# A change to a kernel

A Trainium2 kernel in raw Bass. Each change is traced through the code before it is run; then its result is given, and at the end why.

## The inputs

The reference program's inputs, by name, type and shape:

~~~text
x: float32 [3125, 256]
src: int32 [50000]
dst: int32 [50000]
edge_type_64: int32 [50000]
L0_gnn_fc1_w: float32 [256, 256]
L0_gnn_attn_l1: float32 [8, 32]
L0_gnn_attn_r1: float32 [8, 32]
L0_gnn_bias1: float32 [256]
L0_gnn_fc2_w: float32 [256, 256]
L0_gnn_attn_l2: float32 [1, 256]
L0_gnn_attn_r2: float32 [1, 256]
L0_gnn_bias2: float32 [256]
L0_gnn_wb0: float32 [256, 256]
L0_gnn_bb0: float32 [256]
L0_gnn_wb1: float32 [256, 512]
L0_gnn_bb1: float32 [256]
L1_gnn_query_emb: float32 [256]
L1_gnn_Wq: float32 [256, 256]
L1_gnn_bq: float32 [256]
L1_gnn_Wk: float32 [256, 256]
L1_gnn_bk: float32 [256]
L1_gnn_Wv: float32 [256, 256]
L1_gnn_bv: float32 [256]
L1_gnn_rel_w: float32 [64, 64]
L1_gnn_Wo: float32 [256, 256]
L1_gnn_bo: float32 [256]
L1_gnn_gamma: float32 [256]
L1_gnn_beta: float32 [256]
~~~

## The kernel

This version passes the check below. Parts that the changes do not touch are left out, as marked.

~~~python
import numpy as np
import concourse.bass as bass
from concourse import mybir
from contextlib import ExitStack
F32 = mybir.dt.float32
I32 = mybir.dt.int32
I16 = mybir.dt.int16
BF16 = mybir.dt.bfloat16
ALU = mybir.AluOpType
ACT = mybir.ActivationFunctionType
AX = mybir.AxisListType
P = 128
N, E, D, R = 3125, 50000, 256, 64
BLOCKS = -(-N // P)
NP = BLOCKS * P
TILES = -(-E // P)
TCH = -(-TILES // P)
GROUP = 8
SLOTS = 4
STEP = GROUP * SLOTS
ITEMS = -(-(TILES + BLOCKS - 1) // STEP) * STEP
GROUPS = ITEMS // GROUP
TURNS = ITEMS // STEP
ICH = -(-ITEMS // P)
LAST = ITEMS - (ICH - 1) * P
H1, H2, H3 = 8, 1, 4
# ... lines 27 to 33 stand in the diff
AW = DEG + 1
EPS = 1e-5
class Count:
    def __init__(self, sem):
        self.sem, self.n, self.turn, self.per, self.at = sem, 0, None, 0, 0
    def enter(self, turn, per):
        self.turn, self.per, self.at = turn, per, self.n
    def leave(self, turns):
        assert self.n - self.at == self.per, (self.n - self.at, self.per)
        self.n = self.at + self.per * turns
        self.turn = None
    def add(self, k=1):
        self.n += k
    def value(self):
        return self.n if self.turn is None else self.turn * self.per + self.n
def graph_layers(nc, a, out):
    ctx = ExitStack()
    with ctx:
        def sb(name, shape, dt=F32):
            return ctx.enter_context(nc.sbuf_tensor(name, shape, dt))
        def sem(name):
            return ctx.enter_context(nc.semaphore(name))
# ... lines 56 to 62 left out
        sorted_d = dram("sorted_edges", (TILES * P, ROW), I32)
        rows_d = {k: dram("rows_" + k, (ITEMS, P), I16 if k == "dst" else BF16) for k in row_names}
        ident = sb("ident", [P, P])
        below = sb("below", [P, P])
        before_edge = sb("before_edge", [P, P])
        ones = sb("ones", [P, P])
        iota_free = sb("iota_free", [P, ITEMS])
        part_no = sb("part_no", [P, 1])
        tile_no = sb("tile_no", [P, TCH])
        eps_col = sb("eps_col", [P, 1])
        src_i = sb("src_i", [P, ITEMS], I32)
        src_hi = sb("src_hi", [P, ITEMS])
        block_dst = sb("block_dst", [P, ITEMS])
        block_i = sb("block_i", [P, ITEMS], I32)
        el = sb("el", [P, BLOCKS * H1])
        er = sb("er", [P, BLOCKS, H1])
        deg = sb("deg", [P, BLOCKS])
# ... lines 80 to 86 stand in the diff
        def by_item(heads):
            return scores[:, 0:ITEMS * heads].rearrange("p (h i) -> p i h", h=heads)
# ... lines 89 to 95 stand in the diff
        bias_row = sb("bias_row", [1, 3 * D])
        bias_parts = sb("bias_parts", [3, 3 * D], BF16)
        ones_parts = sb("ones_parts", [3, P], BF16)
        bias_all = sb("bias_all", [P, 2, D])
        rel_sb = sb("rel_sb", [R, R])
        bias1_col = sb("bias1_col", [P, 2])
        query_col = sb("query_col", [P, 2])
        chunk_row = w_a[0:1].rearrange("p k n -> p (k n)").rearrange("p (r c) -> p r c", r=12)
        chunk_col = sb("chunk_col", [P, 4])
        ARENA = 10900
        arena = sb("arena", [P, ARENA])
        def views(*sizes):
            got, at = [], 0
            for n in sizes:
                got.append(arena[:, at:at + n])
                at += n
            assert at <= ARENA
            return got
        ps = ctx.enter_context(nc.psum_tensor("ps", [P, 8, 512], F32))
# ... lines 115 to 138 left out
        onehot_t = v[1].bitcast(BF16).rearrange("p (s a e) -> p s a e", s=2, a=2)
        hi_onehot = v[2].rearrange("p (s g d) -> p s g d", s=2, g=GROUP)
        product = v[3].rearrange("p (s g d) -> p s g d", s=2, g=GROUP)
# ... lines 142 to 166 left out
        sort_row_used = [sem(f"sort_row_used{k}") for k in range(2)]
# ... lines 168 to 175 left out
        phase = {k: sem("stage_done_" + k) for k in ["pe", "act", "dve", "sp"]}
        dve_step, act_step, pool_step = sem("dve_step"), sem("act_step"), sem("pool_step")
# ... lines 178 to 183 left out
        out_made = sem("output_rows_made")
        node_mm = sem("node_products_made")
        node_dve = sem("node_products_read_dve")
        node_act = sem("node_products_read_act")
# ... lines 188 to 197 stand in the diff
        score_read = [sem(f"score_products_read{s}") for s in range(2)]
        pair_mm = sem("pair_products_made")
        pair_read = sem("pair_products_read")
        seg_in = sem("segment_rows_loaded")
# ... lines 202 to 207 left out
        weighted_made = sem("weighted_rows_made")
        sum_mm = sem("sums_made")
        sum_added = sem("sums_added")
        block = ctx.enter_context(nc.Block())
        STAGES = ["items", "node1", "score1", "soft1", "sum1", "node2", "score2", "soft2", "sum2",
                  "node3", "score3", "soft3", "sum3", "final"]
        def begin(eng, name, others):
            k = STAGES.index(name)
            for o in others:
                if k:
                    eng.wait_ge(phase[o], k)
        def pipeline(fori, steps, chain=None, per_block=0):
# ... lines 220 to 232 left out
            with fori(0, BTURNS - 1) as t:
                if chain:
                    chain.enter(t, UB * per_block)
                for j in range(UB):
                    iteration(t + 1, j, False)
                if chain:
                    chain.leave(BTURNS - 1)
            for j in range(lags):
                iteration(BTURNS, j, True)
        def early(t, j, k):
            return isinstance(t, int) and t * UB + j < k
        def nth_block(t, j, stage_no, off):
            return t * UB + (j + off + stage_no * BLOCKS)
        def product_bank(j):
# ... lines 247 to 252 stand in the diff
        def nth(u, s):
            return u * (SLOTS // 2) + s // 2
        HALF = GROUPS // 2
        @block.sync
        def _(sp):
            def end():
                sp.sem_inc(phase["sp"], 1)
# ... lines 260 to 280 left out
            with sp.If(unsorted != 0):
                sp.wait_ge(sort_done, 1)
                with nc.allow_non_contiguous_dma(reason="only for edges out of order"):
                    for k, name in enumerate(["src", "dst", "edge_type_64"]):
                        w = a[name][0:full * P].rearrange("(t e) -> e t", e=P)
                        sp.dma_start(sort_cols[:, k, 0:full], w).then_inc(sort_cols_in, 16)
                        w = a[name][full * P:E].rearrange("(e t) -> e t", t=1)
# ... lines 288 to 294 stand in the diff
                row = a["dst"][full * P:E]
                sp.dma_start(sort_row_i[:, 0, 0:tail], row.partition_broadcast(P)).then_inc(sort_row_in[0], 16)
                sp.wait_ge(sort_done, 3)
                for c in range(TCH):
# ... lines 299 to 305 left out
            sp.dma_start(bias_all[:, 1, :], a["bb0"].broadcast_to([P, D])).then_inc(weights_in[0], 16)
# ... lines 307 to 314 left out
            def load_xt(stage_no):
                def go(t, j):
                    if not early(t, j, UB):
                        sp.wait_ge(node_mm, nth_block(t, j, stage_no, 1 - UB))
                    sp.dma_start(x_t[:, j], x_t_d[:, :, bass.ds((t * UB + j) * P, P)]).then_inc(x_loaded[j], 16)
                return go
            def load_x(t, j):
                if not early(t, j, UB):
                    sp.wait_ge(x_used, nth_block(t, j, 0, 1 - UB))
                sp.dma_start(x_n[:, j], a["x"][bass.ds((t * UB + j) * P, P), :]).then_inc(x_loaded[j], 16)
            def load_v(t, j):
                if not early(t, j, UB):
                    sp.wait_ge(x_used, nth_block(t, j, 1, 1 - UB))
                sp.dma_start(stage[:, j, 1], tab_v[bass.ds((t * UB + j) * P, P), :]).then_inc(x_loaded[j], 16)
            def store(stage_no, *tables):
                def go(t, j):
                    sp.wait_ge(node_act, nth_block(t, j, stage_no, 1))
                    for k, table in enumerate(tables):
                        sp.dma_start(table[bass.ds((t * UB + j) * P, P), :], stage[:, j, k]).then_inc(node_stored[j], 16)
# ... lines 334 to 338 left out
            for k, name in enumerate(["attn_l1", "attn_r1"]):
                sp.dma_start(attn[:, k, :], a[name].broadcast_to([P, D])).then_inc(weights_in[0], 16)
            pipeline(nc.sync.Fori, [(0, load_xt(0)), (4, store(0, tab_feat1))])
            stored(BTURNS)
            end()
            def score_rows(layer, name, first):
                begin(sp, name, ["dve", "pe", "act"])
# ... lines 346 to 352 stand in the diff
                end()
            def seg_rows(name, heads, chunks):
                begin(sp, name, ["dve", "pe", "act"])
# ... lines 356 to 361 left out
            seg_rows("soft1", H1, P // H1)
# ... lines 363 to 368 left out
            sp.dma_start(bias_all[:, 1, :], a["bb1"].broadcast_to([P, D])).then_inc(weights_in[1], 16)
            sp.dma_start(bias1_col[:], a["bias1"]).then_inc(weights_in[1], 16)
            for k, name in enumerate(["attn_l2", "attn_r2"]):
                sp.dma_start(attn[:, k, :], a[name].broadcast_to([P, D])).then_inc(weights_in[1], 16)
# ... lines 373 to 384 left out
            sp.dma_start(bias_all[:, 0, :], a["bias2"].broadcast_to([P, D])).then_inc(weights_in[2], 16)
# ... lines 386 to 400 left out
            for k, name in enumerate(["gamma", "beta"]):
                sp.dma_start(bias_all[:, k, :], a[name].broadcast_to([P, D])).then_inc(weights_in[3], 16)
# ... lines 403 to 405 left out
            def store_out(t, j):
                sp.wait_ge(out_made, nth_block(t, j, 0, 1))
                last = isinstance(t, int) and t * UB + j == BLOCKS - 1
                m = N - (BLOCKS - 1) * P if last else P
                sp.dma_start(out[bass.ds((t * UB + j) * P, m), :], stage[0:m, j, 0]).then_inc(node_stored[j], 16)
            pipeline(nc.sync.Fori, [(0, load_v), (5, store_out)])
            stored(5 * BTURNS)
        @block.gpsimd
        def _(pool):
            step = Count(pool_step)
            def did(ins):
                ins.then_inc(pool_step, 1)
                step.add()
                pool.wait_ge(pool_step, step.value())
            did(nc.gpsimd.memset(tiles_i[:, :, TCH - 1, :], 0))
# ... lines 421 to 426 stand in the diff
            did(nc.gpsimd.memset(ident[:], 0.0))
            nc.gpsimd.affine_select(out=ident[:], in_=ident[:], compare_op=ALU.not_equal, fill=1.0, base=0,
                                    pattern=[[1, P]], channel_multiplier=-1)
# ... lines 430 to 439 left out
            pool.sem_inc(consts, 1)
            pool.wait_ge(order_known, 1)
            unsorted = pool.value_load(order_flag[0:1, 0:1], min_val=0, max_val=1)
            with pool.If(unsorted != 0):
# ... lines 444 to 446 left out
                with nc.gpsimd.Fori(0, TILES) as t:
                    pool.wait_ge(sort_scattered, t * 16)
                    nc.gpsimd.tensor_copy(sort_record[:, 0:4], sort_cols[:, :, bass.ds(t, 1)]).then_inc(sort_copied, 1)
                    pool.wait_ge(sort_copied, t + 2)
                    pool.sem_inc(sort_ready, 1)
                    nc.gpsimd.indirect_dma_start(
                        sorted_d, bass.IndirectOffsetOnAxis(ap=sort_record[:, 3:4], axis=0), sort_record, None,
# ... lines 454 to 475 stand in the diff
            gathers(3, tab_v, "node3")
        @block.tensor
        def _(pe):
            def end():
                pe.sem_inc(phase["pe"], 1)
# ... lines 481 to 487 left out
            for k in range(5):
                for c in range(TCH):
                    lhs = tiles_f[:, k, c, :] if k < 3 else ones[:]
                    rhs = bsel[:, c, :] if k == 3 else sel[:, c, :]
                    last = nc.tensor.matmul(ps[:, k, 0:ITEMS], lhs, rhs, start=c == 0, stop=c == TCH - 1)
            last.then_inc(edge_pe, 1)
            pe.wait_ge(edge_dve, 3)
            for k in range(4):
                w = item_f[:, k, :] if k != 1 else block_dst[:]
                for c in range(ICH):
                    m = P if c < ICH - 1 else LAST
                    last = nc.tensor.transpose(ps[0:m, k, c * P:(c + 1) * P], w[:, c * P:c * P + m], ident[:])
            last.then_inc(edge_pe, 1)
# ... lines 501 to 508 left out
            def terms(lhs, j):
                for k in range(2):
                    last = nc.tensor.matmul(ps[:, 3 + j, 256:272], lhs[:, j, k, :],
                                            w_el[:, k].rearrange("p a h -> p (a h)"), start=k == 0, stop=k == 1)
                return last
# ... lines 514 to 520 left out
            pipeline(nc.tensor.Fori, [(0, node1_products)])
            pe.wait_ge(node_mm, BLOCKS)
            end()
            regs = [pe.alloc_register(f"pe_block{g}") for g in range(GROUP)]
            def blocks(u, s):
                pe.load(regs, block_i[0:1, bass.ds(u * STEP + s * GROUP, GROUP)])
                return [pe.snap(r, min_val=0, max_val=BLOCKS - 1) for r in regs]
# ... lines 528 to 548 stand in the diff
                end()
            def pair_scores(layer, name):
                begin(pe, name, ["dve", "act", "sp"])
# ... lines 552 to 558 stand in the diff
                            for k in range(3):
                                part = query_parts[:, k, bass.ds(bs[g], 1), :].rearrange("p a d -> p (a d)")
                                nc.tensor.matmul(ps[:, g, 0:D], onehot_t[:, s % 2, 1, e], part,
                                                 start=k == 0, stop=k == 2)
                            for k in range(3):
                                last = nc.tensor.matmul(ps[:, g, D:D + R], onehot_t[0:R, s % 2, 0, e],
                                                        rel_parts[:, k, :], start=k == 0, stop=k == 2)
                            last.then_inc(pair_mm, 1)
                pe.wait_ge(pair_mm, ITEMS)
                end()
            def soft(n, name, heads, chunks):
# ... lines 570 to 572 left out
                for j in range(each):
                    last = nc.tensor.transpose(ps[0:m, j // 4, j % 4 * P:(j % 4 + 1) * P],
                                               scores[:, j:ITEMS * heads:each], ident[:])
                last.then_inc(seg_t, 1)
                pe.wait_ge(seg_dve, 3 * n + 1)
                for k in range(4):
                    last = nc.tensor.matmul(ps[0:1, 0, k * P:k * P + m], chunk_col[0:m, k:k + 1], ident[0:m, 0:m],
                                            start=True, stop=True)
                last.then_inc(seg_small, 1)
                pe.wait_ge(seg_dve, 3 * n + 2)
                for k in range(2):
                    last = nc.tensor.matmul(ps[0:m, 1, k:k + 1], chunk_row[:, 8 + k, 0:m], ones[0:1, 0:1],
                                            start=True, stop=True)
                last.then_inc(seg_small, 1)
                pe.wait_ge(seg_exp, n + 1)
                for j in range(each):
                    last = nc.tensor.transpose(ps[:, j // 4, j % 4 * m:(j % 4 + 1) * m],
                                               seg[1][0:m, j * P:(j + 1) * P], ident[0:m, 0:m])
                last.then_inc(seg_back, 1)
                pe.wait_ge(seg_back, n + 1)
                end()
            def sums(n, name, heads, width):
                begin(pe, name, ["dve", "act"])
                with nc.tensor.Fori(0, TURNS) as u:
                    for s in range(SLOTS):
                        pe.wait_ge(weighted_made, u * SLOTS + (s + 1 + n * GROUPS))
                        for g in range(GROUP):
                            pe.wait_ge(sum_added, u * STEP + (s * GROUP + g + 1 + n * (ITEMS + GROUP)))
                            nc.tensor.matmul(ps[:, g, 0:width], onehot[:, s % 2, g, :], weighted[:, s % 2, g, 0:width],
                                             start=True, stop=True).then_inc(sum_mm, 1)
                pe.wait_ge(sum_mm, (n + 1) * ITEMS)
                end()
            def transposes(before):
                def go(t, j):
                    pe.wait_ge(h_made, nth_block(t, j, before, 1))
                    for k in range(2):
                        last = nc.tensor.transpose(ps[:, 3 + j, k * P:(k + 1) * P], h_n[:, j, k * P:(k + 1) * P], ident[:])
                    last.then_inc(t_made, 1)
# ... lines 611 to 617 left out
            def node2_products(t, j):
                bank = product_bank(j)
# ... lines 620 to 628 left out
            pe.wait_ge(node_mm, 2 * BLOCKS)
# ... lines 630 to 636 left out
            def node3_products(t, j):
                pe.wait_ge(ht_copied, nth_block(t, j, 1, 1))
                products_free(t, j, 2)
                for at, w0, w1 in ((ps[:, product_bank(j), :], 0, 2 * D), (ps[:, 3 + j, D:2 * D], 2 * D, 3 * D)):
                    for k in range(2):
                        nc.tensor.matmul(at, h_t[:, j, k, :], w_a[:, k, w0:w1], start=k == 0, stop=False)
                    last = nc.tensor.matmul(at, ones_parts[:], bias_parts[:, w0:w1], start=False, stop=True)
                last.then_inc(node_mm, 1)
            pipeline(nc.tensor.Fori, [(0, transposes(1)), (1, node3_products)])
            pe.wait_ge(node_mm, 3 * BLOCKS)
# ... lines 647 to 653 left out
            def final_products(t, j):
                at = ps[:, product_bank(j), 0:D]
# ... lines 656 to 659 left out
                nc.tensor.matmul(at, ones_parts[:], bias_parts[:, 0:D], start=False, stop=True).then_inc(node_mm, 1)
            pipeline(nc.tensor.Fori, [(0, transposes(2)), (1, final_products)])
        @block.scalar
        def _(act):
            step = Count(act_step)
            def did(ins):
                ins.then_inc(act_step, 1)
                step.add()
                act.wait_ge(act_step, step.value())
            def end():
                act.sem_inc(phase["act"], 1)
# ... lines 671 to 674 left out
            def copy_transposes(before, bias=None, func=ACT.Identity, keep=False):
                def go(t, j):
# ... lines 677 to 681 left out
                    if bias is None:
                        last = nc.scalar.copy(h_t[:, j], ps[:, 3 + j, 0:D].rearrange("p (k n) -> p k n", k=2))
                    else:
                        for k in range(2):
                            last = nc.scalar.activation(h_t[:, j, k], ps[:, 3 + j, k * P:(k + 1) * P], func,
                                                        bias=bias[:, k:k + 1])
                    last.then_inc(ht_copied, 1)
                return go
            def gat_copies(stage_no, heads):
                def go(t, j):
# ... lines 692 to 694 left out
                    got = ps[:, 3 + j, 256:272].rearrange("p (a h) -> p a h", a=2)
                    el_v = el[:, 0:BLOCKS * heads].rearrange("p (b h) -> p b h", h=heads)
                    nc.scalar.copy(block_of(el_v, t, j), got[:, 0:1, 0:heads])
                    nc.scalar.copy(block_of(er, t, j)[:, :, 0:heads], got[:, 1:2, 0:heads]).then_inc(node_act, 1)
                return go
            def soft(n, name, heads, chunks):
# ... lines 701 to 703 left out
                for bank in range(-(-each // 4)):
                    k = min(4, each - 4 * bank) * P
                    last = nc.scalar.copy(seg[1][0:m, 4 * bank * P:4 * bank * P + k], ps[0:m, bank, 0:k])
                last.then_inc(seg_copied, 1)
# ... lines 708 to 711 left out
                for bank in range(-(-each // 4)):
                    k = min(4, each - 4 * bank)
                    last = nc.scalar.copy(view[:, 4 * bank:4 * bank + k],
# ... lines 715 to 717 left out
            def deviation(before, at):
                def go(t, j):
                    act.wait_ge(variance[at], nth_block(t, j, before, 1))
                    nc.scalar.activation(small[:, j, 16 * at + 8:16 * at + 9], small[:, j, 16 * at + 7:16 * at + 8],
                                         ACT.Sqrt, bias=eps_col[:]).then_inc(deviated[at], 1)
# ... lines 723 to 725 left out
            act.wait_ge(node_act, BLOCKS)
# ... lines 727 to 733 left out
            act.wait_ge(node_act, 2 * BLOCKS)
# ... lines 735 to 749 left out
            act.wait_ge(node_act, 3 * BLOCKS)
# ... lines 751 to 757 left out
        def _(dve):
            step = Count(dve_step)
            vec = nc.vector
            def did(ins):
                ins.then_inc(dve_step, 1)
                step.add()
                dve.wait_ge(dve_step, step.value())
            def end():
                dve.sem_inc(phase["dve"], 1)
            def signal(sem):
                dve.sem_inc(sem, 1)
# ... lines 769 to 886 left out
            def residual(stage_no):
                def go(t, j):
                    dve.wait_ge(node_act, nth_block(t, j, stage_no, 1))
                    vec.tensor_tensor(block_of(base, t, j), ps[:, product_bank(j), D:2 * D].unsqueeze(1),
                                      bias_all[:, 1:2, :], ALU.add).then_inc(node_dve, 1)
                return go
            pipeline(vec.Fori, [(0, residual(0))])
            dve.wait_ge(node_dve, BLOCKS)
            end()
            def split(parts, value, rest, factor=1.0):
                did(vec.tensor_scalar(rest, value, factor, None, ALU.mult))
                for k in range(3):
                    did(vec.tensor_scalar(parts[k], rest, 1.0, None, ALU.mult))
                    if k < 2:
                        did(vec.tensor_tensor(rest, rest, parts[k], ALU.subtract))
            def onehots(layer, u, s, used=None):
                z = s % 2
                dve.wait_ge(bcast_in[z], nth(u, s) * 32 + 32 * (layer * HALF + 1))
                vec.tensor_scalar(onehot_t[:, z], bcast[:, z], part_no[:], None,
                                  ALU.is_equal).then_inc(onehot_made[z], 1)
            def gat_scores(layer, name, heads):
                begin(dve, name, ["pe", "act"])
# ... lines 909 to 915 stand in the diff
                        z = s % 2
                        first = u * STEP + s * GROUP
                        if not (ends and s == SLOTS - 1):
                            onehots(layer, u + (s + 1) // SLOTS, (s + 1) % SLOTS)
                        hot = hi_onehot[:, z, :, 0:BLOCKS]
                        did(vec.tensor_tensor(
# ... lines 922 to 944 stand in the diff
                did(vec.memset(chunk_col[:, 0:1], 0.0))
                end()
            def pair_scores(layer, name):
                begin(dve, name, ["pe", "act"])
                split([rel_parts[:, k] for k in range(3)], rel_sb[:], rel_sb[:])
                dve.sem_inc(pair_read, GROUP)
                onehots(layer, 0, 0)
                def turn(u, ends):
                    for s in range(SLOTS):
# ... lines 954 to 960 stand in the diff
                            did(vec.tensor_tensor(key, rows[:, s, g, :].rearrange("p (h d) -> p h d", h=H3),
                                                  ps[:, g, D:D + R].unsqueeze(1).broadcast_to([P, H3, R]), ALU.add))
                            vec.tensor_tensor(product[:, z, g, 0:D], product[:, z, g, 0:D],
                                              ps[:, g, 0:D], ALU.mult).then_inc(pair_read, 1)
                        dve.wait_ge(pair_read, u * STEP + (s + 2) * GROUP)
                        signal(slot_used[s])
                        did(vec.tensor_reduce(by_item(H3)[:, bass.ds(u * STEP + s * GROUP, GROUP), :],
                                              product[:, z, :, 0:D].rearrange("p i (h d) -> p i h d", h=H3),
                                              AX.X, ALU.add))
                with vec.Fori(0, TURNS - 1) as u:
                    step.enter(u, SLOTS * (GROUP + 1))
                    turn(u, False)
                    step.leave(TURNS - 1)
                turn(TURNS - 1, True)
                end()
            def soft(n, name, heads, chunks, rows_before):
# ... lines 977 to 1012 left out
                for k in range(2):
                    did(vec.tensor_scalar(gap[:, 0:L], dst[:, 0:L], chunk_col[0:m, 2 + k:3 + k], -BIG,
                                          ALU.not_equal, ALU.mult))
                    did(vec.scalar_tensor_tensor(top[:, 0:L], gap[:, 0:L], chunk_col[0:m, k:k + 1], top[:, 0:L],
                                                 ALU.add, ALU.max))
                did(vec.tensor_tensor(score[:, 0:L], score[:, 0:L], top[:, 0:L], ALU.subtract))
                signal(seg_dve)
                end()
# ... lines 1021 to 1063 stand in the diff
                did(vec.tensor_scalar(inv_sum[:, :, 0:heads], acc[:, :, D:D + heads], 0.5, None, ALU.max))
                did(vec.reciprocal(inv_sum[:, :, 0:heads], inv_sum[:, :, 0:heads]))
                did(vec.tensor_scalar(inv_deg, deg[:], 1.0, None, ALU.max))
                did(vec.reciprocal(inv_deg, inv_deg))
            def mean_rows(t, j, heads):
                did(vec.tensor_tensor(h_n[:, j].rearrange("p (h d) -> p h d", h=heads),
                                      block_of(acc, t, j)[:, 0, 0:D].rearrange("p (h d) -> p h d", h=heads),
                                      block_of(inv_sum, t, j)[:, 0, 0:heads].unsqueeze(2).broadcast_to(
                                          [P, heads, D // heads]), ALU.mult))
# ... lines 1073 to 1075 left out
            def statistics(t, j, row, at):
                did(vec.bn_stats(small[:, j, 16 * at:16 * at + 6], row))
                signal(stats_made)
                vec.bn_aggr(small[:, j, 16 * at + 6:16 * at + 8], small[:, j, 16 * at:16 * at + 6]).then_inc(variance[at], 1)
            def inverse_deviation(t, j, before, at):
                dve.wait_ge(deviated[at], nth_block(t, j, before, 1))
                got = small[:, j, 16 * at + 9:16 * at + 10]
# ... lines 1083 to 1091 left out
            def node2_rows(t, j):
                slot_free(t, j, 0)
                mean_rows(t, j, H1)
                vec.scalar_tensor_tensor(h_n[:, j], block_of(base, t, j)[:, 0], inv_deg[:, bass.ds(t * UB + j, 1)],
                                         h_n[:, j], ALU.mult, ALU.add).then_inc(h_made, 1)
            pipeline(vec.Fori, [(0, node2_rows), (2, residual(1))], step, 1)
            dve.wait_ge(node_dve, 2 * BLOCKS)
# ... lines 1099 to 1119 left out
            def node3_norm(t, j):
                mean, inv = inverse_deviation(t, j, 0, 0)
                vec.tensor_scalar(h_n[:, j], h_n[:, j], mean, inv, ALU.subtract, ALU.mult).then_inc(h_made, 1)
            def query_copies(t, j):
                dve.wait_ge(node_act, nth_block(t, j, 2, 1))
                factor = float(R) ** -0.5
                got, rest = ps[:, product_bank(j), 0:D], tmp_n[:, j]
# ... lines 1127 to 1133 left out
            dve.wait_ge(node_dve, 3 * BLOCKS)
# ... lines 1135 to 1145 left out
            def final_rows(t, j):
# ... lines 1147 to 1149 left out
                vec.scalar_tensor_tensor(h_n[:, j], stage[:, j, 1, :], inv_deg[:, bass.ds(t * UB + j, 1)],
                                         h_n[:, j], ALU.mult, ALU.add).then_inc(h_made, 1)
# ... lines 1152 to 1166 left out
            def outer_norm(t, j):
                mean, inv = inverse_deviation(t, j, 0, 1)
                dve.wait_ge(node_stored[j], t * 16 + 16 * 4 * BTURNS)
                vec.tensor_scalar(stage[:, j, 0, :], tmp_n[:, j], mean, inv, ALU.subtract,
                                  ALU.mult).then_inc(out_made, 1)
# ... lines 1172 to 1201 left out
~~~

## The check

Each version is built for the chip and then run in the instruction-level simulator with its race detector on. The run must end, and the outputs must be finite and agree with the reference within bounds. A version can fail by a data race, a semaphore race, a deadlock, NaN or inf, wrong values, a read of memory that it has not written, or a refusal by the build. The simulator fills memory that was never written with NaN and refuses most reads of bytes that still belong to an earlier tile.

## Change 1, to the kernel above

~~~diff
--- before.py
+++ after.py
@@ -27,7 +27,9 @@
 UB = 5
 PIECE = 23
 ROW = 16
+RINGS = [2 * SLOTS, 2 * SLOTS, SLOTS, SLOTS]
 BTURNS = BLOCKS // UB
+PICKS = BLOCKS + 3
 BIG = 1.0e30
 PAD_DST = NP - 1
 DEG = D + H1
@@ -80,7 +82,7 @@
         acc = sb("acc", [P, BLOCKS, AW])
         base = sb("base", [P, BLOCKS, D])
         el_parts = sb("el_parts", [P, 3, BLOCKS * H1], BF16)
-        er_parts = sb("er_parts", [P, 3, BLOCKS, H1], BF16)
+        er_parts = sb("er_parts", [P, BLOCKS * 3 * H1], BF16)
         rel_parts = sb("rel_parts", [R, 3, R], BF16)
         query_parts = sb("query_parts", [P, 3, BLOCKS, D], BF16)
         scores = sb("scores", [P, ITEMS * H1])
@@ -89,7 +91,10 @@
         rows = sb("rows", [P, SLOTS, GROUP, D])
         bias_split = rows[0:1, 0].rearrange("p g d -> p (g d)").bitcast(BF16)[:, 0:3 * 3 * D].rearrange(
             "p (k d) -> p k d", k=3)
-        index_slot = sb("index_slot", [P, SLOTS, GROUP], I32)
+        more_rows = query_parts[:].rearrange("p k b d -> p (k b d)").bitcast(F32)[:, 0:SLOTS * GROUP * D].rearrange(
+            "p (s g d) -> p s g d", s=SLOTS, g=GROUP)
+        row_slots = [rows[:, s] for s in range(SLOTS)] + [more_rows[:, s] for s in range(SLOTS)]
+        index_slot = sb("index_slot", [P, 2 * SLOTS, GROUP], I32)
         w_a = sb("w_a", [P, 2, 3 * D])
         w_b = sb("w_b", [P, 2, D])
         w_el = sb("w_el", [P, 2, 2, H1])
@@ -188,10 +193,10 @@
         node_stored = [sem(f"node_rows_stored{j}") for j in range(UB)]
         variance = [sem(f"variance_made{k}") for k in range(2)]
         deviated = [sem(f"deviation_made{k}") for k in range(2)]
-        gathered = [sem(f"rows_gathered{s}") for s in range(SLOTS)]
+        gathered = [sem(f"rows_gathered{s}") for s in range(2 * SLOTS)]
         slot_claimed = sem("rows_slot_claimed")
         stats_made = sem("row_statistics_made")
-        slot_used = [sem(f"rows_used{s}") for s in range(SLOTS)]
+        slot_used = [sem(f"rows_used{s}") for s in range(2 * SLOTS)]
         bcast_in = [sem(f"item_rows_broadcast{s}") for s in range(2)]
         onehot_made = [sem(f"onehot_made{s}") for s in range(2)]
         score_mm = [sem(f"score_products_made{s}") for s in range(2)]
@@ -247,6 +252,8 @@
             return (0, 1, 2, 0, 1)[j]
         def block_of(buf, t, j):
             return buf[:, bass.ds(t * UB + j, 1)]
+        def uses(n, s):
+            return sum((GROUPS - 1 - s) // ring + 1 for ring in RINGS[0:n] if s < ring)
         x_t_d = a["x_t"].rearrange("(k p) n -> p k n", k=2)
         def halves(w):
             return w.rearrange("(k p) n -> p k n", k=2)
@@ -288,7 +295,7 @@
                         sp.dma_start(sort_cols[0:tail, k, full:full + 1], w).then_inc(sort_cols_in, 16)
                 with nc.sync.Fori(0, full // 2) as t:
                     for k in range(2):
-                        sp.wait_ge(sort_row_used[k], t)
+                        sp.wait_ge(sort_row_used[k], t + 1)
                         row = a["dst"][bass.ds(t * (2 * P) + k * P, P)]
                         sp.dma_start(sort_row_i[:, k], row.partition_broadcast(P)).then_inc(sort_row_in[k], 16)
                 sp.wait_ge(sort_done, 2)
@@ -346,7 +353,7 @@
                 flat = [rows_d[x].rearrange("i e -> (i e)") for x in (first, "block_dst")]
                 with nc.sync.Fori(0, TURNS) as u:
                     for s in range(SLOTS):
-                        sp.wait_ge(onehot_made[s % 2], nth(u, s) + layer * HALF)
+                        sp.wait_ge(onehot_made[s % 2], nth(u, s) + (layer * HALF + 1))
                         for k in range(2):
                             row = flat[k][bass.ds(u * (STEP * P) + s * GROUP * P, GROUP * P)]
                             sp.dma_start(bcast[:, s % 2, k], row.partition_broadcast(P)).then_inc(bcast_in[s % 2], 16)
@@ -421,6 +428,8 @@
             did(nc.gpsimd.memset(tiles_i[:, 1, TCH - 1, :], PAD_DST))
             did(nc.gpsimd.memset(next_i[:, TCH - 1, :], PAD_DST))
             pool.sem_inc(consts, 1)
+            for credit in slot_used + onehot_made + score_read + sort_row_used:
+                pool.sem_inc(credit, 1)
             nc.gpsimd.memset(ones[:], 1.0)
             nc.gpsimd.memset(eps_col[:], EPS)
             nc.gpsimd.memset(ones_parts[:], 1.0)
@@ -454,22 +463,34 @@
                     ).then_inc(sort_scattered, 16)
                 pool.wait_ge(sort_scattered, TILES * 16)
                 pool.sem_inc(sort_done, 1)
-            def gathers(nth_pass, table, name):
-                k = STAGES.index(name)
-                pool.wait_ge(phase["sp"], k + 1)
-                with nc.gpsimd.Fori(0, TURNS) as u:
-                    step.enter(u, SLOTS)
-                    for s in range(SLOTS):
-                        pool.wait_ge(gathered[s], (u + nth_pass * TURNS) * (16 * GROUP))
-                        did(nc.gpsimd.tensor_copy(index_slot[:, s], src_i[:, bass.ds(u * STEP + s * GROUP, GROUP)]))
-                        pool.wait_ge(slot_used[s], u + nth_pass * TURNS)
-                        pool.sem_inc(slot_claimed, 1)
-                        for g in range(GROUP):
-                            nc.gpsimd.indirect_dma_start(
-                                rows[:, s, g, :], None, table,
-                                bass.IndirectOffsetOnAxis(ap=index_slot[:, s, g:g + 1], axis=0),
-                            ).then_inc(gathered[s], 16)
-                    step.leave(TURNS)
+            def gathers(n, table, name):
+                ring, turns, rest = RINGS[n], (GROUPS - 1) // RINGS[n], (GROUPS - 1) % RINGS[n] + 1
+                pool.wait_ge(phase["sp"], STAGES.index(name) + 1)
+                def indices(u, s):
+                    for k in (s, s + 1):
+                        pool.wait_ge(gathered[k], u * (16 * GROUP) + (uses(n, k) * 16 * GROUP))
+                    nc.gpsimd.tensor_copy(
+                        index_slot[:, s:s + 2].rearrange("p s g -> p (s g)"),
+                        src_i[:, bass.ds(u * (ring * GROUP) + s * GROUP, 2 * GROUP)]).then_inc(pool_step, 1)
+                def gather(u, s):
+                    if s % 2 == 0:
+                        pool.wait_ge(pool_step, u * (ring // 2) + (s // 2 + 1 + step.n))
+                    elif isinstance(u, bass.RegisterHandle) or s + 1 < rest or u < turns:
+                        indices(u + (s + 1) // ring, (s + 1) % ring)
+                    pool.wait_ge(slot_used[s], u + (uses(n, s) + 1))
+                    pool.sem_inc(slot_claimed, 1)
+                    for g in range(GROUP):
+                        nc.gpsimd.indirect_dma_start(
+                            row_slots[s][:, g, :], None, table,
+                            bass.IndirectOffsetOnAxis(ap=index_slot[:, s, g:g + 1], axis=0),
+                        ).then_inc(gathered[s], 16)
+                indices(0, 0)
+                with nc.gpsimd.Fori(0, turns) as u:
+                    for s in range(ring):
+                        gather(u, s)
+                for s in range(rest):
+                    gather(turns, s)
+                step.add(GROUPS // 2)
             gathers(0, tab_feat1, "node1")
             gathers(1, tab_feat2, "node2")
             gathers(2, tab_k, "node3")
@@ -528,21 +549,21 @@
             def gat_scores(layer, name, heads):
                 begin(pe, name, ["dve", "act", "sp"])
                 w = BLOCKS * heads
+                er_blocks = er_parts[:, 0:3 * w].rearrange("p (b x) -> p b x", b=BLOCKS)
                 with nc.tensor.Fori(0, TURNS) as u:
                     for s in range(SLOTS):
                         bs = blocks(u, s)
-                        pe.wait_ge(onehot_made[s % 2], nth(u, s) + (layer * HALF + 1))
-                        pe.wait_ge(score_read[s % 2], nth(u, s) + layer * HALF)
+                        pe.wait_ge(onehot_made[s % 2], nth(u, s) + (layer * HALF + 2))
+                        pe.wait_ge(score_read[s % 2], nth(u, s) + (layer * HALF + 1))
                         for g in range(GROUP):
-                            bank, at = s % 2 * 4 + g // 2, g % 2 * (w + heads)
+                            bank, at = s % 2 * 4 + g // 2, g % 2 * D
                             e = slice(g * P, (g + 1) * P)
                             for k in range(3):
                                 nc.tensor.matmul(ps[:, bank, at:at + w], onehot_t[:, s % 2, 0, e],
                                                  el_parts[:, k, 0:w], start=k == 0, stop=k == 2)
-                            for k in range(3):
-                                part = er_parts[:, k, bass.ds(bs[g], 1), 0:heads].rearrange("p a h -> p (a h)")
-                                last = nc.tensor.matmul(ps[:, bank, at + w:at + w + heads],
-                                                        onehot_t[:, s % 2, 1, e], part, start=k == 0, stop=k == 2)
+                            last = nc.tensor.matmul(ps[:, bank, at + w:at + w + 3 * heads], onehot_t[:, s % 2, 1, e],
+                                                    er_blocks[:, bass.ds(bs[g], 1), :].rearrange("p a x -> p (a x)"),
+                                                    start=True, stop=True)
                         last.then_inc(score_mm[s % 2], 1)
                 for s in range(2):
                     pe.wait_ge(score_mm[s], (layer + 1) * HALF)
@@ -552,7 +573,7 @@
                 with nc.tensor.Fori(0, TURNS) as u:
                     for s in range(SLOTS):
                         bs = blocks(u, s)
-                        pe.wait_ge(onehot_made[s % 2], nth(u, s) + (layer * HALF + 1))
+                        pe.wait_ge(onehot_made[s % 2], nth(u, s) + (layer * HALF + 2))
                         for g in range(GROUP):
                             pe.wait_ge(pair_read, u * STEP + (s * GROUP + g + 1))
                             e = slice(g * P, (g + 1) * P)
@@ -909,7 +930,9 @@
                 w = BLOCKS * heads
                 split([el_parts[:, k, 0:w] for k in range(3)], el[:, 0:w], el[:, 0:w])
                 er_v = er[:, :, 0:heads]
-                split([er_parts[:, k, :, 0:heads] for k in range(3)], er_v, er_v)
+                er_blocks = er_parts[:, 0:3 * w].rearrange("p (b k h) -> p b k h", b=BLOCKS, k=3)
+                split([er_blocks[:, :, k, :] for k in range(3)], er_v, er_v)
+                did(vec.memset(hi_onehot[:, :, :, BLOCKS:PICKS], 1.0))
                 onehots(layer, 0, 0)
                 def turn(u, ends):
                     for s in range(SLOTS):
@@ -922,23 +945,17 @@
                             hot, iota_free[:, 0:BLOCKS].unsqueeze(1).broadcast_to([P, GROUP, BLOCKS]),
                             src_hi[:, bass.ds(first, GROUP)].unsqueeze(2).broadcast_to([P, GROUP, BLOCKS]), ALU.is_equal))
                         dve.wait_ge(score_mm[z], nth(u, s) + (layer * HALF + 1))
-                        for q in range(GROUP // 2):
-                            got = ps[:, z * 4 + q, 0:2 * (w + heads)].rearrange("p (i x) -> p i x", i=2)
-                            picked = vec.tensor_tensor(
-                                product[:, z, 2 * q:2 * q + 2, 0:w].rearrange("p i (h b) -> p i h b", h=heads),
-                                got[:, :, 0:w].rearrange("p i (b h) -> p i h b", h=heads),
-                                hot[:, 2 * q:2 * q + 2, :].unsqueeze(2).broadcast_to([P, 2, heads, BLOCKS]), ALU.mult)
-                        did(picked)
-                        source = product[:, z, :, w:w + heads]
-                        did(vec.tensor_reduce(source, product[:, z, :, 0:w].rearrange("p i (h b) -> p i h b", h=heads),
-                                              AX.X, ALU.add))
-                        four = ps[:, z * 4:z * 4 + 4, 0:2 * (w + heads)].rearrange("p q (i x) -> p q i x", i=2)
-                        pairs = source.rearrange("p (q i) h -> p q i h", i=2)
-                        did(vec.tensor_tensor(pairs, pairs, four[:, :, :, w:w + heads], ALU.add))
+                        got = ps[:, z * 4:z * 4 + 4, :].rearrange("p q (i x) -> p (q i) x", i=2)[:, :, 0:PICKS * heads]
+                        picked = product[:, z, :, 0:PICKS * heads].rearrange("p i (h b) -> p i h b", h=heads)
+                        did(vec.tensor_tensor(picked, got.rearrange("p i (b h) -> p i h b", h=heads),
+                                              hi_onehot[:, z, :, 0:PICKS].unsqueeze(2).broadcast_to(
+                                                  [P, GROUP, heads, PICKS]), ALU.mult))
                         signal(score_read[z])
+                        source = product[:, z, :, PICKS * heads:PICKS * heads + heads]
+                        did(vec.tensor_reduce(source, picked, AX.X, ALU.add))
                         vec.scalar_tensor_tensor(by_item(heads)[:, bass.ds(first, GROUP), :], source, 0.2, source, ALU.mult, ALU.max)
                 with vec.Fori(0, TURNS - 1) as u:
-                    step.enter(u, SLOTS * 4)
+                    step.enter(u, SLOTS * 3)
                     turn(u, False)
                     step.leave(TURNS - 1)
                 turn(TURNS - 1, True)
@@ -954,7 +971,7 @@
                         z = s % 2
                         if not (ends and s == SLOTS - 1):
                             onehots(layer, u + (s + 1) // SLOTS, (s + 1) % SLOTS)
-                        dve.wait_ge(gathered[s], (u + (2 * TURNS + 1)) * (16 * GROUP))
+                        dve.wait_ge(gathered[s], u * (16 * GROUP) + ((uses(2, s) + 1) * 16 * GROUP))
                         for g in range(GROUP):
                             dve.wait_ge(pair_mm, u * STEP + (s * GROUP + g + 1))
                             key = product[:, z, g, 0:D].rearrange("p (h d) -> p h d", h=H3)
@@ -1021,43 +1038,44 @@
             regs = [dve.alloc_register(f"dve_block{g}") for g in range(GROUP)]
             def sums(n, name, heads, width, nth_pass):
                 begin(dve, name, ["pe", "act"])
+                ring, turns, rest = RINGS[nth_pass], (GROUPS - 1) // RINGS[nth_pass], (GROUPS - 1) % RINGS[nth_pass] + 1
                 did(vec.memset(weighted[:, :, :, DEG:AW], 1.0))
                 dve.sem_inc(sum_added, GROUP)
                 def build(u, s, peeled=False):
                     z = s % 2
-                    first = u * STEP + s * GROUP
-                    dve.wait_ge(gathered[s], (u + (nth_pass * TURNS + 1)) * (16 * GROUP))
+                    first = u * (ring * GROUP) + s * GROUP
+                    dve.wait_ge(gathered[s], u * (16 * GROUP) + ((uses(nth_pass, s) + 1) * 16 * GROUP))
                     if not peeled:
-                        dve.wait_ge(sum_mm, u * STEP + (s * GROUP - GROUP + n * ITEMS))
+                        dve.wait_ge(sum_mm, u * (ring * GROUP) + (s * GROUP - GROUP + n * ITEMS))
                     vec.tensor_tensor(onehot[:, z], iota_free[:, 0:P].unsqueeze(1).broadcast_to([P, GROUP, P]),
                                       block_dst[:, bass.ds(first, GROUP)].unsqueeze(2).broadcast_to([P, GROUP, P]),
                                       ALU.is_equal)
                     share = by_item(heads)[:, bass.ds(first, GROUP), :]
                     vec.tensor_copy(weighted[:, z, :, D:D + heads], share)
                     vec.tensor_tensor(weighted[:, z, :, 0:D].rearrange("p i (h d) -> p i h d", h=heads),
-                                      rows[:, s].rearrange("p i (h d) -> p i h d", h=heads),
+                                      row_slots[s].rearrange("p i (h d) -> p i h d", h=heads),
                                       share.unsqueeze(3).broadcast_to([P, GROUP, heads, D // heads]),
                                       ALU.mult).then_inc(weighted_made, 1)
                 def add(u, s):
-                    dve.load(regs, block_i[0:1, bass.ds(u * STEP + s * GROUP, GROUP)])
+                    dve.load(regs, block_i[0:1, bass.ds(u * (ring * GROUP) + s * GROUP, GROUP)])
                     bs = [dve.snap(r, min_val=0, max_val=BLOCKS - 1) for r in regs]
-                    dve.wait_ge(weighted_made, u * SLOTS + (s + 1 + n * GROUPS))
+                    dve.wait_ge(weighted_made, u * ring + (s + 1 + n * GROUPS))
                     dve.sem_inc(slot_used[s], 1)
                     for g in range(GROUP):
                         i = s * GROUP + g
-                        dve.wait_ge(sum_mm, u * STEP + (i + 1 + n * ITEMS))
-                        dve.wait_ge(sum_added, u * STEP + (i + GROUP + n * (ITEMS + GROUP)))
+                        dve.wait_ge(sum_mm, u * (ring * GROUP) + (i + 1 + n * ITEMS))
+                        dve.wait_ge(sum_added, u * (ring * GROUP) + (i + GROUP + n * (ITEMS + GROUP)))
                         to = acc[:, bass.ds(bs[g], 1), 0:width].rearrange("p a d -> p (a d)")
                         vec.tensor_tensor(to, to, ps[:, g, 0:width], ALU.add).then_inc(sum_added, 1)
                 build(0, 0, peeled=True)
-                with vec.Fori(0, TURNS - 1) as u:
-                    for s in range(SLOTS):
-                        build(u + (s + 1) // SLOTS, (s + 1) % SLOTS)
+                with vec.Fori(0, turns) as u:
+                    for s in range(ring):
+                        build(u + (s + 1) // ring, (s + 1) % ring)
                         add(u, s)
-                for s in range(SLOTS):
-                    if s + 1 < SLOTS:
-                        build(TURNS - 1, s + 1)
-                    add(TURNS - 1, s)
+                for s in range(rest):
+                    if s + 1 < rest:
+                        build(turns, s + 1)
+                    add(turns, s)
                 dve.wait_ge(sum_added, (n + 1) * (ITEMS + GROUP))
                 end()
             def inverses(heads):
~~~

### Trace

1. Hunks in order.
- Constants `RINGS`, `PICKS`.
- `er_parts` flattened to [P, 600] BF16.
- `more_rows` aliases `query_parts`; `row_slots`; `index_slot` has 8 slots.
- `gathered`, `slot_used` grow to 8 semaphores.
- `uses(n, s)`.
- Waits on `sort_row_used` and `onehot_made` in SP rise by 1.
- Pool gives one credit to `slot_used`, `onehot_made`, `score_read`, `sort_row_used`.
- `gathers` is rewritten with paired index copies.
- PE score products: offset 256 per item, one `er` matmul of 3*heads columns; waits rise by 1.
- DVE scores: `er_blocks`, a memset of `hi_onehot`, one multiply, one reduce, 3 steps per slot.
- `pair_scores` has a new `gathered` wait.
- `sums` uses ring lengths and `row_slots`.

2. Constants. BLOCKS=25, TILES=391, ITEMS=416, GROUPS=52, TURNS=13, HALF=26, PICKS=28. Ring 8: `turns`=51//8=6, `rest`=51%8+1=4, and 6*8+4=52. Ring 4: `turns`=12, `rest`=4, again 52. `uses(1,s)` is 7 for s<4 and 6 for s≥4, which sums to 52. `uses(2,s)` is 14 or 12; `uses(3,s)` for s<4 is 27.

3. Credits. Can a first wait be met by the wrong increment? SP's first `onehot_made[0] >= 1` can be met only by the credit, because DVE's `onehots` waits on `bcast_in`, which SP's DMA raises after that wait. Load k waits for 1+k, so k one-hots have read the buffer. PE waits `nth + layer*HALF + 2`: credit plus one made. `score_read` first waits 1, and DVE signals only after `score_mm`, which PE raises after that wait. SP's `sort_row_used[k]` waits t+1, which keeps the old spacing; its incrementing lines are left out. `slot_used` is credited by Pool itself, the engine that waits on it. In each case the credit is ordered ahead of the other increments.

4. Pool index copies. Copies per pass with ring 8: 1 (`indices(0, 0)`), 6*4 in the loop (s=1,3,5,7), 1 in the tail (s=1; at s=3 neither `4 < 4` nor `6 < 6` holds). That is 26 = `GROUPS // 2`. Ring 4: 1+12*2+1=26. The wait at even s is `u*(ring//2) + s//2 + 1 + step.n`: beyond `step.n`, first trip 1, u=3 s=4 gives 15, u=6 s=2 gives 26. Only one copy is outstanding at each wait. If the loop variable were not a `RegisterHandle`, `u < turns` would decide at s=3; its behaviour is the builder's and is not printed.

5. Could an index slot be overwritten while gathers still read it? `indices(u, s)` waits for `gathered[k] >= (u + uses)*128`, the full count of the earlier eight gathers. The Trainium skill's DMA page says only the full increment means all data landed; eight DMAs share one semaphore, but the wait is for their whole total, so no partial count passes it. Those gathers were issued before: at s=7 the copy for (u+1, 0) needs (u, 0) and (u, 1). No cycle. `src_i` reaches 384+16+16=416 at u=6, s=2, in bounds.

6. Row slots. The gather waits `slot_used[s] >= u + uses + 1`. In pass 0, slot 4: u=0 needs 1 (credit), u=5 needs 6. Pass 1 begins at 7 for slot 4 and 8 for slot 0. Pass 2 starts at 15 and pass 3 at 28. `pair_scores` signals 13 times per slot for s<4, and 14+13=27, so the counts agree. DVE's `gathered` waits are the same totals times 128, plus one use.

7. `more_rows` needs 4*8*256=8192 fp32 of 9600 available in `query_parts`. It is used only in passes 0 and 1. The third layer writes `query_parts` in node3 on DVE, after `sums` has waited for every `gathered` slot and every `weighted_made`. Pass 2 uses only `rows`. Closed by `RINGS[2] == SLOTS`.

8. `sums` with ring 8. For group q=8u+s, `build` waits `sum_mm >= 8(q-1) + n*416`, so group q-2 is finished before half z is reused. `weighted_made >= q+1+n*52`, and PE's `u * SLOTS + s + 1` counts the same q. The tail runs build(6,1..3) and add(6,0..3); (6,0) is built in the loop at u=5, s=7. `s % 2` alternates across the wrap because the ring is even.

9. PSUM layout. heads=8: w=200, er at 200..223, second item at 256..479, inside one 512-column bank. heads=1: 25+3=28. `start=True` clears the bank's bits, not its data, and the groups run one after another, so no open sum is broken. DVE reads columns 0:224 of each half, exactly the written ones, after `score_mm`; PE then works in the other four banks.

10. Arithmetic. `er_blocks` holds (b k h); PE takes 3*heads columns of a block in (k h) order. DVE views 224 as (b h) with b=28, so b=25,26,27 are the three parts. `hi_onehot[..., 25:28]` is 1.0, so the reduce adds the selected `el` and the three `er` parts. `product` needs 28*8+8=232 columns; `pair_scores` uses 256. One PSUM operand, one SBUF operand, three free dims. Three `did` calls match `SLOTS * 3`. `score_read` follows the waited multiply, the only PSUM read. The width of `hi_onehot` is left out, but the old explicit `0:BLOCKS` slice suggests more than 25 columns.

11. The new `did(vec.memset(hi_onehot[:, :, :, BLOCKS:PICKS], 1.0))` stands before `onehots(layer, 0, 0)`. What orders it after the node stage? `begin(dve, name, ["pe", "act"])` omits "sp". SP's last `store` DMAs read `stage` and are joined only by `stored(BTURNS)` and SP's `end()`. Earlier arena writes by DVE in this stage came after `bcast_in`, hence after SP; this one does not. If `stage` shares arena bytes with `hi_onehot`, this is an unordered write against a DMA read. The views of `stage` and the offset of `v[2]` are in left-out lines, so the overlap cannot be shown.

12. Weighing. All counts, rings and PSUM columns close. The riskiest access is the early memset: its order against SP's stores rests on disjoint arena views that are not printed, and the printed lines do not show a collision. The other new access, gathers into `more_rows`, closes on `slot_used` and on ring 4 in pass 2. A pass is the likelier forecast, with a data race as the main alternative.

Verdict before the run: it passes the check (chance of passing: 64 in 100).

### Result

The version failed with a data race.

~~~text
RaceCondition: Single-core race (core 0)
WRITE(arena) without proper synchronization with prior op READ(arena) that updates node_rows_stored1 to 80, but this WRITE only waited on node_rows_stored1 >= 64. The prior op is SDMA packets on HWDGE queue of SP (qSPDynamicHW) engines 0,1,2,3,4,5,6,7,8,9,10,11,12,13,14,15 (#71 on engine 0).
Prior Instruction I-253 :  SP DMACopy wait:S[node_products_read_act]>=22 out=[dt.float32@tab_feat1_set+688128:[[256, 128], [1, 256]]] in=[dt.float32@arena_set+4352:[[10900, 128], [1, 256]]] queue=qSPDynamicHW mode=Copy oob_is_err=True cce_op=AluOpType.bypass single_packet=False ant_dge_precooked=True  update:S[node_rows_stored1]+=16
Current Instruction I-6902 : DVE Memset wait:S[dve_step]>=65 out=[dt.float32@arena_set+4121:[[10900, 128], [32, 16], [1, 3]]] mode=Const constant=1065353216  update:S[dve_step]++1
~~~

## Trying a fix

Step 11 found it: the Memset of `hi_onehot` columns `BLOCKS:PICKS`, from arena offset 4121, strikes the store to `tab_feat1` still reading from 4352. The message has DVE holding only `node_rows_stored1` >= 64, where that store brings 80. The memset must come after SP's joined stores; `onehots(layer, 0, 0)` already waits on `bcast_in` for that.

~~~diff
--- before.py
+++ after.py
@@ -933,6 +933,6 @@
                 er_blocks = er_parts[:, 0:3 * w].rearrange("p (b k h) -> p b k h", b=BLOCKS, k=3)
                 split([er_blocks[:, :, k, :] for k in range(3)], er_v, er_v)
+                onehots(layer, 0, 0)
                 did(vec.memset(hi_onehot[:, :, :, BLOCKS:PICKS], 1.0))
-                onehots(layer, 0, 0)
                 def turn(u, ends):
                     for s in range(SLOTS):
~~~

The first `bcast_in` increments come from loads that SP issues after `stored(BTURNS)`, so the swapped memset follows every store of the node stage. It still precedes the first multiply that reads the three columns, and the number of `did` calls before the loop is unchanged. Layer 2 gets the same order, if its left-out SP lines join the stores likewise. The remaining risk is a second fault hidden behind this one, in the gathers or credits. Chance of passing: 85 in 100.

The patched version passed the check.

The pass confirms that the memset is ordered once it stands behind `onehots(layer, 0, 0)`; no chip ran it. The patch cures the fault and gives up only the memset's chance to run during the `bcast_in` wait. The forecast's "follows every store of the node stage" rests on the left-out body of `stored` in layer 1 too, so that part is a guess. The printed lines show no second place to mend.

## Why change 1 failed

The rule comes from the code and the Trainium skill's DMA page: a DMA's full completion count, not a partial one, shows that it has finished. Before the change, the printed DVE writes to `hi_onehot` and `product` all stood behind the first `onehots` call. On a chip the result could be wrong: a memset ahead of that store's read would put 1.0 into rows of `tab_feat1`.

The trace in hindsight. Step 11 found the right access and the missing order, then let it go with "the overlap cannot be shown", and step 12 ranked a pass above the race. Both treated unprinted offsets as if disjoint views were the likelier case.

The printed code pointed the other way. `stage` is not among the printed `sb` buffers, while `views` restarts at 0 in one arena of 10900 columns. `product` takes at least 4096 and `onehot_t` 2048. The node stages need `stage` (5*2*256 = 2560) beside `x_t`, `x_n`, `h_n`, `h_t` and `tmp_n`. If those are arena views, the two sets cannot both fit without sharing. The exact columns come only from the message.

The trace itself noted that the memset lacked the `bcast_in` wait that the earlier arena writes had. With that, a data race was the better forecast. The patched version moves that one line and passes, which agrees with the recounts of rings, credits, PSUM columns and indices.

To carry over. When a change adds or moves a write to a buffer carved from an arena shared between stages, check that it is ordered after every earlier read or write of the same bytes through the previous stage's views. That includes the DMAs that SP issued: a DMA's full completion count shows that it has finished, whether waited on directly or through a later signal.
